# A change to a kernel

A Trainium2 kernel in raw Bass. Each change is traced through the code before it is run; then its result is given, and at the end why.

## The inputs

The reference program's inputs, by name, type and shape:

~~~text
x: float32 [8, 256, 256]
ctx_768: float32 [8, 120, 192]
L0_xattn_W_proj: float32 [192, 256]
L0_xattn_b_proj: float32 [256]
L0_xattn_g_state: float32 [256]
L0_xattn_beta_state: float32 [256]
L0_xattn_g_input: float32 [256]
L0_xattn_beta_input: float32 [256]
L0_xattn_g_out: float32 [256]
L0_xattn_beta_out: float32 [256]
L0_xattn_W_u: float32 [512, 256]
L0_xattn_b_u: float32 [256]
L0_xattn_W_r: float32 [512, 256]
L0_xattn_b_r: float32 [256]
L0_xattn_W_n: float32 [512, 256]
L0_xattn_b_n: float32 [256]
L1_xattn_ln1_g: float32 [256]
L1_xattn_ln1_b: float32 [256]
L1_xattn_a1_Wq: float32 [256, 1024]
L1_xattn_a1_Wk: float32 [256, 1024]
L1_xattn_a1_Wv: float32 [256, 1024]
L1_xattn_a1_Wo: float32 [1024, 256]
L1_xattn_a1_bo: float32 [256]
L1_xattn_ln2_g: float32 [256]
L1_xattn_ln2_b: float32 [256]
L1_xattn_a2_Wq: float32 [256, 1024]
L1_xattn_a2_Wk: float32 [192, 1024]
L1_xattn_a2_Wv: float32 [192, 1024]
L1_xattn_a2_Wo: float32 [1024, 256]
L1_xattn_a2_bo: float32 [256]
L1_xattn_ln3_g: float32 [256]
L1_xattn_ln3_b: float32 [256]
L1_xattn_ff_Wp: float32 [256, 2048]
L1_xattn_ff_bp: float32 [2048]
L1_xattn_ff_Wo: float32 [1024, 256]
L1_xattn_ff_bo: float32 [256]
~~~

## The kernel

This version passes the check below. Parts that the changes do not touch are left out, as marked.

~~~python
from collections import namedtuple
from contextlib import ExitStack
import concourse.bass as bass
from concourse import mybir
F32 = mybir.dt.float32
F32R = mybir.dt.float32r
ALU = mybir.AluOpType
ACT = mybir.ActivationFunctionType
AX = mybir.AxisListType
B, S, D = 8, 256, 256
SC, DC = 120, 192
HEADS, DH = 16, 64
PAIRS = HEADS // 2
FF = 1024
KT = D // 128
NT = S // 128
EPS = 1e-5
L0B = 2
L0T = L0B * NT
# ... lines 20 to 26 stand in the diff
         "L1_xattn_ln3_g", "L1_xattn_ln3_b"]
NPC = KT * len(PCOLS) + 2 * FF // 128
ROWS = ["L0_xattn_b_proj", "L0_xattn_g_out", "L0_xattn_beta_out", "L1_xattn_a1_bo", "L1_xattn_a2_bo", "L1_xattn_ff_bo"]
# ... lines 30 to 33 left out
KTILES = {"L0_xattn_W_proj": 2, "L0_xattn_W_r": 4, "L0_xattn_W_u": 4, "L0_xattn_W_n": 4,
          "L1_xattn_a1_Wq": 2, "L1_xattn_a1_Wk": 2, "L1_xattn_a1_Wv": 2, "L1_xattn_a1_Wo": PAIRS,
          "L1_xattn_a2_Wq": 2, "L1_xattn_a2_Wk": 2, "L1_xattn_a2_Wv": 2, "L1_xattn_a2_Wo": PAIRS,
          "L1_xattn_ff_Wp": 2, "L1_xattn_ff_Wo": FF // 128}
NCOL = {w: D if w.startswith("L0") or w.endswith("Wo") else 2 * FF if w.endswith("Wp") else HEADS * DH for w in KTILES}
# ... lines 39 to 46 left out
Unit = namedtuple("Unit", "src at width half scaled")
# ... lines 48 to 50 left out
def columns(name, half):
# ... lines 52 to 54 left out
    return Unit(((c, half * HALF, HALF, 0, False), (c + 1, half * HALF, HALF, HALF, twice)),
                AT[name], 2 * CH, half, name.endswith("Wq"))
# ... lines 57 to 65 left out
Phase = namedtuple("Phase", "n cols gamma beta bias wo")
A1 = Phase(1, S, "L1_xattn_ln1_g", "L1_xattn_ln1_b", "L1_xattn_a1_bo", "L1_xattn_a1_Wo")
A2 = Phase(2, SC, "L1_xattn_ln2_g", "L1_xattn_ln2_b", "L1_xattn_a2_bo", "L1_xattn_a2_Wo")
FFN = Phase(3, 0, "L1_xattn_ln3_g", "L1_xattn_ln3_b", "L1_xattn_ff_bo", "L1_xattn_ff_Wo")
STEPS = 2 * B * PAIRS
def phase_of(b):
    return (A1, A2, FFN)[b // B]
def products_until(b, g):
    if b < B:
        return PAIRS * b + g + 1
    return PAIRS * B + 6 * (b - B) + (2, 2, 3, 3, 5, 5, 6, 6)[g]
def key_product(b, c):
    return PAIRS * B + 6 * (b - B) + (1, 4)[c]
def query_product(b, c):
    return PAIRS * B + 6 * (b - B) + (2, 3, 5, 6)[c]
# ... lines 81 to 86 left out
def build(nc, x, ctx_p, weights, params, rows, ident_in, x1_dram, x2_dram, x3_dram, out):
    es = ExitStack()
    with es:
        def sb(name, shape, dt=F32, where=es):
            return where.enter_context(nc.sbuf_tensor(name, shape, dt))
        def sem(name):
            return es.enter_context(nc.semaphore(name))
        WH = sb("w_hi", [128, 8 * CH], F32R)
        WL = sb("w_lo", [128, 8 * CH], F32R)
# ... lines 96 to 98 left out
        ident = sb("ident", [128, 128])
# ... lines 100 to 157 left out
            rb0 = sb("l0_rows_bc", [128, 3, D], where=l0)
            x1o = sb("l0_out", [128, L0T, D], where=l0)
        with ExitStack() as l1:
            cin = sb("ctx_in", [SC, D], where=l1)
            ch = sb("cT_hi", [128, KT, SC], F32R, where=l1)
            cl = sb("cT_lo", [128, SC], F32R, where=l1)
            xb = sb("x_plus_bias", [128, 2, NT, D], where=l1)
            negmax = sb("negmax", [128, 2, NT, 2], where=l1)
            expsum = sb("expsum", [128, 2, NT, 2], where=l1)
            rs = sb("rsum", [128, 2, NT * 2], where=l1)
# ... lines 168 to 183 stand in the diff
            hf = xhat
            hh = sb("hT_hi", [128, 2, KT, S], F32R, where=l1)
            hl = sb("hT_lo", [128, 2, KT, S], F32R, where=l1)
            mv1 = sb("mean_var_h", [128, NT, 2], where=l1)
            st61 = sb("bn6_h", [128, NT, 6], where=l1)
            rstd1 = sb("rstd_h", [128, NT], where=l1)
# ... lines 190 to 195 left out
        bank = [es.enter_context(nc.psum_tensor(f"bank{i}", [128, 512], F32)) for i in range(8)]
# ... lines 197 to 200 left out
        zeros_ready = sem("zeros_ready")
# ... lines 202 to 204 left out
        z = {n: sem("l0_" + n) for n in (
            "x_in0", "x_in1", "c_in0", "c_in1", "rows_in", "xT", "cT", "xT_full", "xT_hi", "xT_split", "cT_hi", "cT_split", "stats",
            "rstd", "xhat", "tokT", "tok", "tokT_hi", "tokT_split", "tok_full", "tok_hi", "tok_split", "scores",
            "negmax", "exp", "pT", "pT_hi", "pT_split", "routed", "rstats", "rrstd", "rhat", "psT", "ps_full",
            "ps_hi", "ps_split", "inT", "in_full", "in_hi", "in_split", "gate_r", "tanh_r", "rps", "rps_hi",
            "rps_split", "gate_u", "tanh_u", "kept", "gate_n", "cand", "new_step", "new", "new_tok", "ostats", "orstd",
            "ohat", "scaled", "out", "stored")}
# ... lines 212 to 221 stand in the diff
            a = AT[name] + kt * NCOL[name] + lo_col
            return WH[:, a:a + n], WL[:, a:a + n]
        def load_weights(sp, first, last):
            for n in range(first, last):
                if n >= STAGES:
                    sp.wait_ge(w_ready, n - STAGES + 1)
                for c, col, width, at, twice in UNITS[n].src:
                    dst, src, done = stage[:, n % STAGES, at:at + width], weights[c][:, col:col + width], staged[n % STAGES]
                    if twice:
                        sp.dma_start(dst[0:RC, :], src[0:RC, :]).then_inc(done, 16)
                        sp.dma_start(dst[RC:2 * RC, :], src[0:RC, :]).then_inc(done, 16)
                    else:
                        sp.dma_start(dst, src).then_inc(done, 16)
        def unit_of(buf, n):
            u = UNITS[n]
            part = buf[:, u.at:u.at + u.width].rearrange("p (a n) -> p a n", a=2)
            return part[:, :, u.half * HALF:(u.half + 1) * HALF]
        def weights_hi(act, n):
            act.wait_ge(staged[n % STAGES], staged_until(n))
            src, dst = stage[:, n % STAGES, :].rearrange("p (a n) -> p a n", a=2), unit_of(WH, n)
            if UNITS[n].scaled:
                nc.scalar.mul(dst, src, DH ** -0.5).then_inc(w_hi_ready, 1)
            else:
                nc.scalar.copy(dst, src).then_inc(w_hi_ready, 1)
        def weights_lo(dve, n):
            dve.wait_ge(staged[n % STAGES], staged_until(n))
            dve.wait_ge(w_hi_ready, n + 1)
            src, dst, hi = stage[:, n % STAGES, :].rearrange("p (a n) -> p a n", a=2), unit_of(WL, n), unit_of(WH, n).bitcast(F32)
            if UNITS[n].scaled:
                nc.vector.scalar_tensor_tensor(out=dst, in0=src, scalar=DH ** -0.5, in1=hi,
                                               op0=ALU.mult, op1=ALU.subtract).then_inc(w_ready, 1)
            else:
                nc.vector.tensor_tensor(dst, src, hi, ALU.subtract).then_inc(w_ready, 1)
        def v_bank(b, c):
            if b == 0 and c in (0, 2):
                return bank[(4, 0, 3)[c]]
            return bank[7 if b < B or c == 0 else 3]
        def v_rows(b):
# ... lines 260 to 268 stand in the diff
            return bank[4][:, :].rearrange("p (k n) -> p k n", k=KT)[:, :, 0:L0B * SC]
        def c_bank(b):
            return bank[4 if b == B else 7]
# ... lines 272 to 275 left out
        def k_src(b, c, e):
            return k_bank(b, c)[e * DH:(e + 1) * DH, 0:4 * SC].rearrange("p (g n) -> p g n", g=4)
        def k_dst(buf, c, e):
            return buf[e * DH:(e + 1) * DH, 4 * c:4 * c + 4, e * SC:(e + 1) * SC]
# ... lines 280 to 287 left out
        def score_bank(G, e):
            return bank[(2 * G + e) % 3 if G < STEPS // 2 else G % 3]
        def scores_at(G, e, t):
            if G < STEPS // 2:
                return score_bank(G, e)[:, t * S:(t + 1) * S]
            return score_bank(G, e)[:, t * S + e * SC:t * S + (e + 1) * SC]
        def cols_of(G):
            return S if G < STEPS // 2 else SC
# ... lines 296 to 299 left out
        def _(sp):
            for a in (z, y):
                sp.sem_inc(a["stored"], 16)
            def batches(dram, first, n):
                return dram[bass.ds(first, n), :, :].rearrange("b (t p) d -> p (b t) d", p=128)
            def load_x(it):
                if it >= 2:
                    sp.wait_ge(z["xT"], it - 1)
                    sp.wait_ge(z["xhat"], it - 1)
                sp.dma_start(x0[:, it % 2, :, :], batches(x, it * L0B, L0B)).then_inc(z[f"x_in{it % 2}"], 16)
            def load_c(it):
                if it >= 2:
                    sp.wait_ge(z["cT"], it - 1)
                csrc = ctx_p[bass.ds(it * L0B, L0B), :, :].rearrange("b s d -> s b d")
                sp.dma_start(c0[:, it % 2, :, 0:DC], csrc[:, :, 0:DC]).then_inc(z[f"c_in{it % 2}"], 16)
                sp.dma_start(c0[:, it % 2, :, DC:D], csrc[:, :, 128:DC]).then_inc(z[f"c_in{it % 2}"], 16)
            def store_first(it):
                sp.wait_ge(z["out"], it + 1)
                sp.dma_start(batches(x1_dram, it * L0B, L0B), x1o[:, :, :]).then_inc(z["stored"], 16)
            load_c(0)
            sp.dma_start(ident[:, :], ident_in).then_inc(consts_in, 16)
            load_x(0)
            sp.dma_start(pp[:, :], params).then_inc(consts_in, 16)
            load_weights(sp, 0, 1)
            for i in range(len(ROWS)):
                sp.dma_start(row(ROWS[i]), rows[i:i + 1, :].partition_broadcast(128)).then_inc(z["rows_in"], 16)
            load_weights(sp, 1, STAGES)
            load_x(1)
            load_c(1)
            load_weights(sp, STAGES, 12 - STAGES)
# ... lines 330 to 333 left out
            load_weights(sp, 12 - STAGES, 12)
            source = (x1_dram, x2_dram, x3_dram)
            result = (x2_dram, x3_dram, out)
            def load(b):
                if b >= 1:
                    sp.wait_ge(y["xb"], b)
                    sp.wait_ge(y["xhat"], b * NT)
                if b >= B:
                    sp.wait_ge(y["stored"], 16 * (b - B + 2))
                sp.dma_start(xin[:, :, :], batches(source[b // B], b % B, 1)).then_inc(y["in"], 16)
            def load_context(b):
                if b > B:
                    sp.wait_ge(y["cT"], b - B)
                csrc = ctx_p[bass.ds(b - B, 1), :, :].rearrange("b s d -> (b s) d")
                sp.dma_start(cin[:, 0:DC], csrc[:, 0:DC]).then_inc(y["c_in"], 16)
                sp.dma_start(cin[:, DC:D], csrc[:, 128:DC]).then_inc(y["c_in"], 16)
# ... lines 350 to 355 stand in the diff
            sp.wait_ge(z["xhat"], NI)
            sp.wait_ge(z["xT"], NI)
            load_context(B)
# ... lines 359 to 381 stand in the diff
            nc.gpsimd.memset(neg_half[:, :], -0.5).then_inc(neg_half_ready, 1)
            pool.wait_ge(neg_half_ready, 1)
            def scale_and_shift(inv, var, shift, nm, stats, done, it):
# ... lines 385 to 387 left out
                nc.gpsimd.tensor_tensor(shift[:, :], nm[:, :], inv[:, :], ALU.mult).then_inc(done, 1)
            def state_scale(it):
                scale_and_shift(rstdx, vx, nmrx, negmx, z["stats"], z["rstd"], it)
            def full_xT(it):
# ... lines 392 to 394 left out
                nc.gpsimd.tensor_tensor(xTf[:, it % 2, :, :], xTh[:, :, :].bitcast(F32), xTl[:, :, :].bitcast(F32),
                                        ALU.add).then_inc(z["xT_full"], 1)
            def gain_out(it):
# ... lines 398 to 400 left out
                for t in range(L0T):
                    last = nc.gpsimd.tensor_tensor(x1o[:, t, :], x1o[:, t, :], row("L0_xattn_g_out"), ALU.mult)
                last.then_inc(z["scaled"], 1)
                pool.wait_ge(z["scaled"], it + 1)
                for t in range(L0T):
                    last = nc.gpsimd.tensor_tensor(x1o[:, t, :], x1o[:, t, :], row("L0_xattn_beta_out"), ALU.add)
# ... lines 407 to 411 left out
            def first_layer(it):
                front = it + 1 < NI
# ... lines 414 to 418 left out
                if front:
                    if it + 1 == LAST:
                        inverse_std(0)
# ... lines 422 to 432 stand in the diff
                pool.wait_ge(y["stats"], (b + 1) * 3 * NT)
                nc.gpsimd.tensor_tensor(rstd1[:, :], mv1[:, :, 1], neg_half[:, 0:NT], ALU.pow
                                        ).then_inc(y["rstd"], 1)
            def add_bias(b):
                pool.wait_ge(y["in"], (b + 1) * 16)
                if b >= 2:
                    pool.wait_ge(y["out"], b - 1)
# ... lines 440 to 462 stand in the diff
                    add_bias(b + 1)
                if G >= 1:
                    split_o(G - 1)
            def first_constants():
                nc.gpsimd.memset(ones[:, :], 1.0).then_inc(neg_half_ready, 1)
# ... lines 468 to 471 left out
            for it in range(NI):
                first_layer(it)
            first_constants()
            out_scale(LAST)
            step(0)
            gain_out(LAST)
            for G in range(1, STEPS):
                step(G)
            for b in range(2 * B, 3 * B):
                if b == 2 * B:
                    split_o(STEPS - 1)
# ... lines 483 to 486 left out
        def _(act):
# ... lines 488 to 491 left out
            def hi_xT(it):
# ... lines 493 to 495 left out
                for kt in range(KT):
                    nc.scalar.copy(xTh[:, kt, :], bank[(5, 0)[kt]][:, :]).then_inc(z["xT_hi"], 1)
            def hi_context(it):
                act.wait_ge(z["cT"], it + 1)
                nc.scalar.copy(cTh[:, :, :], first_c()).then_inc(z["cT_hi"], 1)
# ... lines 501 to 506 left out
            def hi_tokens(it):
                act.wait_ge(z["tok_full"], it + 1)
                nc.scalar.copy(tkh[:, :, :], tkf[:, :, :]).then_inc(z["tok_hi"], 1)
# ... lines 510 to 515 left out
            def hi_pT(it):
                act.wait_ge(z["pT"], it + 1)
                nc.scalar.copy(pTh0[:, :], bank[2][0:SC, :]).then_inc(z["pT_hi"], 1)
            def state_gains(it):
# ... lines 520 to 524 left out
                for kt in range(KT):
                    act.wait_ge(z["ps_full"], KT * it + kt + 1)
                    nc.scalar.copy(psh[:, kt, :], psf[:, kt, :]).then_inc(z["ps_hi"], 1)
            def routed_gains(it):
# ... lines 529 to 533 left out
                for kt in range(KT):
                    act.wait_ge(z["in_full"], KT * it + kt + 1)
                    nc.scalar.copy(inh[:, kt, :], inf[:, kt, :]).then_inc(z["in_hi"], 1)
# ... lines 537 to 550 left out
            def normalise_out(it):
                act.wait_ge(z["orstd"], 2 * (it + 1))
                act.wait_ge(z["stored"], 16 * (it + 1))
# ... lines 554 to 557 left out
            def reset_tanh(it):
# ... lines 559 to 562 left out
                for m in range(KT):
                    act.wait_ge(z["rps"], it * KT + m + 1)
# ... lines 565 to 575 left out
            def first_layer(it):
# ... lines 577 to 591 left out
                if it + 2 < NI:
# ... lines 593 to 595 left out
            def last_group():
                prepare(0)
                routed_gains(LAST)
                act.wait_ge(z["xT_full"], NI)
                round_self(0, 0)
                reset_tanh(LAST)
                weights_hi(act, 8)
                round_context(B)
                update_tanh(LAST)
                candidate_tanh(LAST)
                normalise_out(LAST - 1)
            def prepare(b):
                act.wait_ge(y["h_full"], (b + 1) * KT)
                nc.scalar.copy(hh[:, b % 2, :, :], hf[:, :, :]).then_inc(y["h_hi"], 1)
            def round_context(b):
                act.wait_ge(y["cT"], b - B + 1)
                nc.scalar.copy(ch[:, :, :], c_src(b)).then_inc(y["cT_hi"], 1)
            def softmax_pair(G):
                cols = cols_of(G)
                for e in range(2):
                    act.wait_ge(y["negmax"], 2 * G + e + 1)
                    for t in range(NT):
                        last = nc.scalar.activation(p[:, G % 2, e, t * cols:(t + 1) * cols],
                                                    scores_at(G, e, t), ACT.Exp,
                                                    bias=negmax[:, G % 2, t, e:e + 1],
                                                    accum_out=expsum[:, G % 2, t, e:e + 1])
                    last.then_inc(y["exp"], 1)
            def round_pT(G):
                r, n = (128, NT * S) if cols_of(G) == S else (SC, S)
# ... lines 625 to 633 stand in the diff
            def round_keys(b, c):
                act.wait_ge(y["qk"], key_product(b, c))
                for e in range(2):
                    last = nc.scalar.copy(k_dst(kdh, c, e), k_src(b, c, e))
                last.then_inc(y["qk_hi"], 1)
            def round_queries(b, c):
                act.wait_ge(y["qk"], query_product(b, c))
# ... lines 641 to 647 stand in the diff
                if i == 4:
                    round_values(b, 1)
                if i == 5:
# ... lines 651 to 671 left out
                    weights_hi(act, 9 + i // 2)
                if turn and i <= 2:
                    weights_hi(act, 12 + i)
# ... lines 675 to 681 stand in the diff
                if i == 4 and more:
                    round_context(b + 1)
                if i == 5 and more:
# ... lines 685 to 688 left out
                if G + 1 < STEPS:
# ... lines 690 to 699 left out
                    round_queries(b + 1, i - 5)
                if b == B and i in (3, 4):
                    act.wait_ge(y["wo"], B)
# ... lines 703 to 709 stand in the diff
                    act.wait_ge(y["up"], it * 8 + j + 1)
                    if 8 * it + j >= 2:
                        act.wait_ge(y["glu"], it * 8 + j - 1)
                    nc.scalar.activation(gl[:, j % 2, :], bank[j % 4][:, S:2 * S], ACT.Gelu,
                                         bias=pp[:, NPC - 8 + j:NPC - 7 + j]).then_inc(y["gelu"], 1)
# ... lines 715 to 721 stand in the diff
                    prepare(b + 1)
            def round_f(it, j):
                act.wait_ge(y["glu"], it * 8 + j + 1)
                if it >= 1:
                    act.wait_ge(y["down"], 8 * (it - 1) + j + 1)
                nc.scalar.copy(fh[:, j, :], fu[:, j % 2, :]).then_inc(y["f_hi"], 1)
# ... lines 728 to 741 left out
            for it in range(LAST):
# ... lines 743 to 750 left out
            normalise_out(LAST)
            for G in range(1, STEPS // 2):
                step_self(G)
            for G in range(STEPS // 2, STEPS):
# ... lines 755 to 758 left out
        def _(dve):
            dve.wait_ge(consts_in, 16 * 2)
            def statistics(src, dst, n, sm, base):
# ... lines 762 to 765 left out
                for t in range(n):
                    nc.vector.bn_aggr(dst[:, t, :], st61[:, t, :]).then_inc(sm, 1)
                dve.wait_ge(sm, base + 2 * n)
                for t in range(n):
                    nc.vector.tensor_scalar(dst[:, t, 1:2], dst[:, t, 1:2], EPS, None, ALU.add).then_inc(sm, 1)
            def normalise(dst, src, stat, inv, n, done):
                for t in range(n):
                    nc.vector.tensor_scalar(dst(t), src(t), stat[:, t, 0:1], inv[:, t:t + 1],
                                            ALU.subtract, ALU.mult).then_inc(done, 1)
            steps = 0
            def moments(src, dst):
# ... lines 777 to 782 left out
                for t in range(L0T):
                    last = nc.vector.bn_aggr(dst[:, t, :], st6[:, t, :])
# ... lines 785 to 787 left out
            def state_stats(it):
# ... lines 789 to 793 left out
                nc.vector.tensor_scalar(vx[:, :], mvx[:, :, 1], EPS, None, ALU.add).then_inc(z["stats"], 1)
# ... lines 795 to 812 left out
            def full_tokens(it):
# ... lines 814 to 816 left out
                nc.vector.tensor_tensor(tkf[:, :, :], bank[4][0:SC, :].rearrange("p (b n) -> p b n", b=L0B),
                                        row("L0_xattn_b_proj")[0:SC].unsqueeze(1).broadcast_to([SC, L0B, D]),
                                        ALU.add).then_inc(z["tok_full"], 1)
# ... lines 820 to 823 left out
            def max_first(it):
# ... lines 825 to 828 left out
                nc.vector.tensor_scalar(nms0[:, :], nm0[:, :], D ** -0.5, None, ALU.mult).then_inc(z["negmax"], 1)
            def lo_pT(it):
                dve.wait_ge(z["pT_hi"], it + 1)
# ... lines 832 to 845 left out
            def routed_stats(it):
# ... lines 847 to 855 left out
                nc.vector.tensor_tensor(ve2[:, :], mv2[:, :, 1], e2[:, :], ALU.add).then_inc(z["rstats"], 1)
            def out_stats(it):
# ... lines 858 to 862 left out
                nc.vector.tensor_scalar(ve[:, :], mv[:, :, 1], 4.0 * EPS, None, ALU.add).then_inc(z["ostats"], 1)
            def reset_product(it):
                for m in range(KT):
                    dve.wait_ge(z["tanh_r"], it * KT + m + 1)
                    nc.vector.scalar_tensor_tensor(out=tr[:, m, :], in0=tr[:, m, :], scalar=1.0, in1=psf[:, m, :],
                                                   op0=ALU.add, op1=ALU.mult).then_inc(z["rps"], 1)
# ... lines 869 to 881 left out
            def new_state(it):
                nonlocal steps
                dve.wait_ge(z["kept"], it + 1)
                for m in range(KT):
                    dve.wait_ge(z["cand"], it * KT + m + 1)
                    nc.vector.scalar_tensor_tensor(out=cand[:, m, :], in0=tu[:, m, :], scalar=1.0, in1=cand[:, m, :],
                                                   op0=ALU.add, op1=ALU.mult).then_inc(z["new_step"], 1)
# ... lines 889 to 892 left out
            def first_layer(it):
# ... lines 894 to 914 left out
                if it + 2 < NI:
# ... lines 916 to 920 left out
            def last_group():
                prepare_lo(0)
                lo_routed(LAST)
                self_low(0, 0)
                reset_product(LAST)
                lo_reset(LAST)
                weights_lo(dve, 8)
                context_low(B)
                out_stats(LAST - 1)
                kept_state(LAST)
                new_state(LAST)
# ... lines 932 to 937 left out
            def prepare_full(b, bk):
                dve.wait_ge(y["hT"], b + 1)
                for kt in range(KT):
                    nc.vector.tensor_scalar(hf[:, kt, :], bank[bk][:, kt * S:(kt + 1) * S],
                                            pcol(phase_of(b).gamma, kt), pcol(phase_of(b).beta, kt), ALU.mult, ALU.add
# ... lines 943 to 952 left out
            def row_max(G):
                dve.wait_ge(y["scores"], G + 1)
                if cols_of(G) == S:
# ... lines 956 to 959 left out
                else:
                    nc.vector.tensor_reduce(
                        negmax[:, G % 2, :, :],
                        score_bank(G, 0)[:, :].rearrange("p (t n) -> p t n", t=NT)[:, :, 0:2 * SC]
                        .rearrange("p t (e n) -> p t e n", e=2), AX.X, ALU.max, negate=True
# ... lines 965 to 971 stand in the diff
                for e in range(2):
                    dve.wait_ge(y["pT_hi"], 2 * G + e + 1)
# ... lines 974 to 984 stand in the diff
                if b == 0:
                    dve.wait_ge(z["stored"], 16 * (NI + 1))
                if b < 2 * B:
                    dve.wait_ge(y["wo"], b + 1)
                else:
                    dve.wait_ge(y["down"], 8 * (b - 2 * B + 1))
                for t in range(NT):
                    acc = bank[7][:, t * D:(t + 1) * D] if b < 2 * B else bank[7 - t][:, 0:D]
                    last = nc.vector.tensor_tensor(xo[:, t, :], acc, xb[:, b % 2, t, :], ALU.add)
# ... lines 994 to 1004 left out
            def queries_low(b, c):
                dve.wait_ge(y["qk_hi"], query_product(b, c))
                nc.vector.tensor_tensor(qkl[:, 2 * c:2 * c + 2, 0, :], q_src(b, c),
                                        qkh[:, 2 * c:2 * c + 2, 0, :].bitcast(F32),
# ... lines 1009 to 1015 stand in the diff
                turn = b == B - 1
                inverse_sums(G)
# ... lines 1018 to 1051 left out
                    weights_lo(dve, 12 + i)
                if turn and i >= 5:
                    weights_lo(dve, 10 + i)
# ... lines 1055 to 1061 stand in the diff
                inverse_sums(G)
                if G + 1 < STEPS:
                    row_max(G + 1)
# ... lines 1065 to 1089 left out
                if b == B and i == 0:
                    zero_keys(1, G)
                if b == B and i in (3, 4):
# ... lines 1093 to 1099 stand in the diff
                    nc.vector.memset(k_[0:DH, 4 * c:4 * c + 4, SC:2 * SC].bitcast(F32), 0.0)
                    last = nc.vector.memset(k_[DH:128, 4 * c:4 * c + 4, 0:SC].bitcast(F32), 0.0)
                last.then_inc(zeros_ready, 1)
# ... lines 1103 to 1106 left out
            def feed_forward(b):
                it = b - 2 * B
                for j in range(FF // 128):
                    dve.wait_ge(y["gelu"], it * 8 + j + 1)
                    if 8 * it + j >= 2:
                        dve.wait_ge(y["f_lo"], it * 8 + j - 1)
                    nc.vector.scalar_tensor_tensor(out=fu[:, j % 2, :], in0=bank[j % 4][:, 0:S],
                                                   scalar=pp[:, NPC - 16 + j:NPC - 15 + j], in1=gl[:, j % 2, :],
                                                   op0=ALU.add, op1=ALU.mult).then_inc(y["glu"], 1)
# ... lines 1116 to 1122 stand in the diff
                    if b + 1 < 3 * B:
                        if j == 3:
                            prepare_stats(b + 1)
# ... lines 1126 to 1148 left out
            for it in range(LAST):
# ... lines 1150 to 1156 left out
            out_stats(LAST)
            for G in range(STEPS // 2):
                step_self(G)
            for G in range(STEPS // 2, STEPS):
# ... lines 1161 to 1164 left out
        def _(pe):
            def product(dst, terms):
                n = len(terms)
                for i, ((lh, ll), (rh, rl)) in enumerate(terms):
                    nc.tensor.matmul(dst, lh, rh, start=(i == 0), stop=False)
                    nc.tensor.matmul(dst, lh, rl, start=False, stop=False)
                    last = nc.tensor.matmul(dst, ll, rh, start=False, stop=(i == n - 1))
                return last
            pe.wait_ge(consts_in, 16 * 2)
            def context_product(dst, w, x, weights_stay):
                (wh0, wl0), (wh1, wl1), (xh0, xl0, x1) = *w, x
                pairs = ((wh0, xh0), (wh0, xl0), (wl0, xh0), (wh1, x1), (wl1, x1))
                for i, (a, c) in enumerate(pairs):
                    last = nc.tensor.matmul(dst, *((a, c) if weights_stay else (c, a)), start=(i == 0), stop=(i == 4))
# ... lines 1179 to 1223 left out
            def first_pT(it):
# ... lines 1225 to 1227 left out
                last.then_inc(z["pT"], 1)
# ... lines 1229 to 1257 left out
            def new_T(it):
                pe.wait_ge(z["new"], KT * (it + 1))
                pe.wait_ge(z["in_full"], KT * min(it + 2, NI))
# ... lines 1261 to 1274 left out
            def first_layer(it):
# ... lines 1276 to 1289 left out
                if it + 2 < NI:
                    first_cT(it + 2)
                gate_n_reset(it)
                if it + 2 < NI:
# ... lines 1294 to 1318 left out
            def last_group():
                gate_r_state(LAST)
                prepare(0, 4)
                gate_u_state()
                routed_T(LAST)
                project_self(0, 0)
                gate_r_routed(LAST)
                pe.wait_ge(y["h_full"], KT)
                context(B)
                new_T(LAST - 1)
                gate_u_routed()
                gate_n_routed(LAST)
                gate_n_reset(LAST)
            def prepare(b, bk):
                pe.wait_ge(y["xhat"], NT * (b + 1))
                for t in range(NT):
                    for kt in range(KT):
                        last = nc.tensor.transpose(bank[bk][:, kt * S + t * 128:kt * S + (t + 1) * 128],
                                                   xhat[:, t, kt * 128:(kt + 1) * 128], ident[:, :])
                last.then_inc(y["hT"], 1)
            def context(b):
                pe.wait_ge(y["c_in"], 32 * (b - B + 1))
                for kt in range(KT):
                    last = nc.tensor.transpose(c_bank(b)[:, kt * 256:kt * 256 + SC], cin[:, kt * 128:(kt + 1) * 128],
                                               ident[0:SC, 0:SC])
                last.then_inc(y["cT"], 1)
            def scores(G):
                b, g = divmod(G, PAIRS)
                if G == 0:
                    pe.wait_ge(z["tanh_u"], KT * NI)
                    pe.wait_ge(z["ohat"], LAST)
                if 1 <= G < STEPS // 2:
                    pe.wait_ge(y["exp"], 2 * G - 1)
                if G >= STEPS // 2:
# ... lines 1353 to 1359 stand in the diff
                        for n, (lhs, rhs) in enumerate(((qkh, qkh), (qkh, qkl), (qkl, qkh))):
                            for e in range(2):
                                pr = slice(e * DH, (e + 1) * DH)
                                last = nc.tensor.matmul(score_bank(G, e)[:, t * S:(t + 1) * S],
                                                        lhs[pr, g, 0, tt], rhs[pr, g, 1, :],
                                                        start=(n == 0), stop=(n == 2))
                    else:
                        last = product(score_bank(G, 0)[:, t * S:t * S + 2 * SC],
                                       [((qkh[:, g, 0, tt], qkl[:, g, 0, tt]), (kdh[:, g, :], kdl[:, g, :]))])
                last.then_inc(y["scores"], 1)
            def transpose_p(G):
                cols = cols_of(G)
                for e in range(2):
                    pe.wait_ge(y["exp"], 2 * G + e + 1)
                    if G == 0 and e == 0:
                        pe.wait_ge(y["v_lo"], value_product(0, 0))
                    if G == 0 and e == 1:
                        pe.wait_ge(y["qk_lo"], products_until(0, 2))
                    if G >= 1:
                        pe.wait_ge(y["pT_lo"], 2 * G + e - 1)
                    for t in range(NT):
                        for j in range(NT if cols == S else 1):
                            n = min(cols, 128)
                            last = nc.tensor.transpose(bank[4 + e][0:n, j * S + t * 128:j * S + (t + 1) * 128],
                                                       p[:, G % 2, e, t * cols + j * 128:t * cols + j * 128 + n],
                                                       ident[:, :])
                    last.then_inc(y["pT"], 1)
# ... lines 1387 to 1410 stand in the diff
                        pe.wait_ge(y["h_full"], KT * (b + 2))
                    else:
                        pe.wait_ge(y["v_lo"], values_until(b + 1, 0))
                    if b % B == 0:
                        pe.wait_ge(w_ready, 12 if b == 0 else 20)
                for g in range(first, last_g):
                    pe.wait_ge(y["o_lo"], b * PAIRS + g + 1)
                    for t in range(NT):
                        tt = slice(t * 128, (t + 1) * 128)
                        wh, wl = wcols(phase_of(b).wo, g, 0, D)
                        dst = bank[7][:, t * D:(t + 1) * D]
                        nc.tensor.matmul(dst, oh[:, g, tt], wh, start=(g == 0 and t == 0), stop=False)
                        nc.tensor.matmul(dst, oh[:, g, tt], wl, start=False, stop=False)
                        last = nc.tensor.matmul(dst, ol[:, g, tt], wh, start=False,
                                                stop=(g == PAIRS - 1 and t == NT - 1))
                if last_g == PAIRS:
                    last.then_inc(y["wo"], 1)
            def hidden(b):
                return [(hh[:, b % 2, kt, :], hl[:, b % 2, kt, :]) for kt in range(KT)]
            def project_self(b, g):
# ... lines 1431 to 1433 left out
                elif b == 0 and g == 2:
                    pe.wait_ge(z["tanh_u"], KT * NI)
                elif b == 0 and g == 3:
                    pe.wait_ge(y["v_lo"], value_product(0, 2))
                else:
                    pe.wait_ge(y["qk_lo"], PAIRS * b + g)
                h = hidden(b)
                for i, w in enumerate((A1W + "q", A1W + "k")):
                    last = product(qk_bank(b, g)[:, i * S:(i + 1) * S],
                                   [(wcols(w, kt, g * 128, 128), h[kt]) for kt in range(KT)])
                last.then_inc(y["qk"], 1)
            def project_values(b, c):
                if b == 0 and c == 0:
                    pe.wait_ge(y["cT_lo"], 1)
                elif b == 0 and c == 2:
                    pe.wait_ge(z["ohat"], LAST)
                else:
                    pe.wait_ge(y["v_lo"], value_product(b, c) - 1)
                if b < B:
# ... lines 1453 to 1456 left out
                    tt = slice(c // 2 * 128, (c // 2 + 1) * 128)
# ... lines 1458 to 1465 left out
                dst = v_bank(b, c)[0:v_rows(b), :]
                if b < B:
                    last = product(dst, list(zip(left, w)))
                else:
                    last = context_product(dst, w, (ch[:, 0, :], cl[:, :], ch[:, 1, :]), False)
# ... lines 1471 to 1482 left out
            def project_queries(b, c):
                pe.wait_ge(y["h_split"], b + 1)
                if c == 0:
                    pe.wait_ge(y["v_lo"], values_until(b - 1, 7))
# ... lines 1487 to 1495 left out
            def step_self(G):
# ... lines 1497 to 1514 left out
                if i == 2:
                    if b == 0:
                        pe.wait_ge(z["ohat"], NI)
# ... lines 1518 to 1564 left out
            def feed_forward(b):
# ... lines 1566 to 1569 left out
                for j in range(FF // 128):
                    if 8 * it + j >= 4:
                        pe.wait_ge(y["glu"], it * 8 + j - 3)
# ... lines 1573 to 1576 left out
                    last.then_inc(y["up"], 1)
# ... lines 1578 to 1590 left out
            def down(it, j):
                pe.wait_ge(y["f_lo"], it * 8 + j + 1)
                for t in range(NT):
                    tt = slice(t * 128, (t + 1) * 128)
                    wh, wl = wcols("L1_xattn_ff_Wo", j, 0, D)
                    dst = bank[7 - t][:, 0:D]
# ... lines 1597 to 1627 left out
def kernel(**inputs):
# ... lines 1629 to 1634 left out
    def tiles(w):
# ... lines 1636 to 1661 left out
    mid = [nc.dram_tensor(f"x{i}_dram", (B, S, D), _mybir.dt.float32, kind="Internal").ap() for i in (1, 2, 3)]
# ... lines 1663 to 1665 left out
~~~

## The check

Each version is built for the chip and then run in the instruction-level simulator with its race detector on. The run must end, and the outputs must be finite and agree with the reference within bounds. A version can fail by a data race, a semaphore race, a deadlock, NaN or inf, wrong values, a read of memory that it has not written, or a refusal by the build. The simulator fills memory that was never written with NaN and refuses most reads of bytes that still belong to an earlier tile.

## Change 1, to the kernel above

~~~diff
--- before.py
+++ after.py
@@ -20,7 +20,8 @@
 CH = 1024
 STAGES = 4
 RC = DC - 128
-VW = 3 * DH
+VW = 2 * DH
+DEEP = 4
 PCOLS = ["L0_xattn_g_state", "L0_xattn_beta_state", "L0_xattn_g_input", "L0_xattn_beta_input",
          "L0_xattn_b_u", "L0_xattn_b_r", "L0_xattn_b_n", "L0_xattn_b_proj",
          "L1_xattn_ln1_g", "L1_xattn_ln1_b", "L1_xattn_ln2_g", "L1_xattn_ln2_b",
@@ -168,16 +169,17 @@
             ones = sb("ones", [128, S], where=l1)
             qkh = sb("qkT_hi", [128, PAIRS, 2, S], F32R, where=l1)
             qkl = sb("qkT_lo", [128, PAIRS, 2, S], F32R, where=l1)
-            vh = sb("v_hi", [128, NT, PAIRS * VW], F32R, where=l1)
-            vl = sb("v_lo", [128, NT, PAIRS * VW], F32R, where=l1)
+            vv = sb("v_hi_lo", [128, NT, HEADS * VW], F32R, where=l1)
             p = sb("p", [128, 2, 2, NT * S], where=l1)
             pTh = sb("pT_hi", [128, 2, 2, NT * S], F32R, where=l1)
             pTl = sb("pT_lo", [128, 2, 2, NT * S], F32R, where=l1)
-            rsw = sb("rsum_wide", [128, 2, NT, 2 * DH], where=l1)
-            rT = sb("rsumT", [128, S], where=l1)
-            of = sb("oT", [128, S], where=l1)
             oh = sb("oT_hi", [128, PAIRS, S], F32R, where=l1)
             ol = sb("oT_lo", [128, PAIRS, S], F32R, where=l1)
+            rT = sb("rsumT", [128, DEEP, S], where=l1)
+            of = sb("oT", [128, DEEP, S], where=l1)
+            ob = sb("oT_low_values", [128, S], where=l1)
+            on = sb("oT_scaled", [128, S], where=l1)
+            pad = sb("l1_spare", [128, 512], where=l1)
             xo = sb("x_out", [128, NT, D], where=l1)
             xin = sb("x_in", [128, NT, D], where=l1)
             xhat = sb("xhat", [128, NT, D], where=l1)
@@ -212,10 +214,13 @@
         y = {n: sem("l1_" + n) for n in (
             "in", "xb", "stats", "rstd", "xhat", "hT", "h_full", "h_hi", "h_split", "out", "stored", "c_in", "cT",
             "cT_hi", "cT_lo", "qk", "qk_hi", "qk_lo", "v", "v_hi", "v_lo", "scores", "negmax", "exp", "rsum",
-            "rsum_wide", "pT", "pT_hi", "pT_lo", "o", "rT_copied", "o_norm", "o_hi", "o_lo", "wo", "up", "gelu", "glu",
+            "rsum_row0", "rsum_row1", "rT0", "rT1", "pT", "pT_hi", "pT_lo", "o", "o_low", "o_sum", "o_norm", "o_hi", "o_lo", "wo", "up", "gelu", "glu",
             "f_hi", "f_lo", "down")}
         NI = B // L0B
         LAST = NI - 1
+        sums_dram = nc.dram_tensor("rsums_dram", (DEEP, 2, S), F32, kind="Internal").ap()
+        def spread_until(G):
+            return y[f"rT{G % 2}"], 32 * (G // 2 + 1)
         def out_banks(it):
             return (6, 7) if it == LAST else (1, 3)
         def wcols(name, kt, lo_col, n):
@@ -260,9 +265,10 @@
             return 128 if b < B else SC
         def v_src(b, c):
             return v_bank(b, c)[0:v_rows(b), :].rearrange("p (g e d) -> p g e d", g=4, e=2)
-        def v_dst(buf, b, c):
-            half = slice(c % 2 * 4 * VW, (c % 2 + 1) * 4 * VW)
-            return buf[0:v_rows(b), c // 2, half].rearrange("p (g s d) -> p g s d", g=4, s=3)[:, :, 0:3:2, :]
+        def v_dst(b, c, low):
+            part = vv[0:v_rows(b), c // 2, c % 2 * 4 * 2 * VW:(c % 2 + 1) * 4 * 2 * VW]
+            part = part.rearrange("p (g s d) -> p g s d", g=4, s=4)
+            return part[:, :, 1:3, :] if low else part[:, :, 0:4:3, :]
         def first_c():
             return bank[4][:, :].rearrange("p (k n) -> p k n", k=KT)[:, :, 0:L0B * SC]
         def first_tokT():
@@ -350,6 +356,21 @@
             def store(b):
                 sp.wait_ge(y["out"], b + 1)
                 sp.dma_start(batches(result[b // B], b % B, 1), xo[:, :, :]).then_inc(y["stored"], 16)
+            def send_sums(G):
+                sp.wait_ge(y["rsum"], G + 1)
+                if G >= DEEP:
+                    sp.wait_ge(*spread_until(G - DEEP))
+                sp.dma_start(sums_dram[G % DEEP, :, :].rearrange("e (q t) -> q e t", t=NT),
+                             rs[:, G % 2, :].rearrange("q (e t) -> q e t", e=2)).then_inc(y[f"rsum_row{G % 2}"], 16)
+            def spread_sums(G):
+                sp.wait_ge(y[f"rsum_row{G % 2}"], 16 * (G // 2 + 1))
+                if G >= 2:
+                    sp.wait_ge(*spread_until(G - 2))
+                if G >= DEEP:
+                    sp.wait_ge(y["o_norm"], G - DEEP + 1)
+                for e in range(2):
+                    sp.dma_start(rT[e * DH:(e + 1) * DH, G % DEEP, :],
+                                 sums_dram[G % DEEP, e:e + 1, :].partition_broadcast(DH)).then_inc(y[f"rT{G % 2}"], 16)
             store_first(0)
             sp.wait_ge(z["stored"], 16 * 2)
             load(0)
@@ -359,23 +380,35 @@
             store_first(1)
             load(1)
             store_first(2)
-            store_first(3)
-            sp.wait_ge(z["stored"], 16 * (NI + 1))
-            load(2)
-            for b in range(3 * B):
-                if b + 3 < 3 * B:
-                    load(b + 3)
+            for G in range(STEPS):
+                b, i = divmod(G, PAIRS)
+                send_sums(G)
+                if G >= 1:
+                    spread_sums(G - 1)
+                if G == 1:
+                    store_first(LAST)
+                if G == 3:
+                    sp.wait_ge(z["stored"], 16 * (NI + 1))
+                if i == 3 and b >= 1:
+                    store(b - 1)
+                if i == 4:
+                    load(b + 2)
+                if i == 5 and B < b + 2 < 2 * B:
+                    load_context(b + 2)
+                if b == 1 and i < 4:
+                    load_weights(sp, 12 + i, 13 + i)
+                if b == B - 1 and 2 <= i < 6:
+                    load_weights(sp, 14 + i, 15 + i)
+                if b == B + 1 and i < 4:
+                    load_weights(sp, 20 + i, 21 + i)
+                if b == 2 * B - 1 and i >= 6:
+                    load_weights(sp, 18 + i, 19 + i)
+            spread_sums(STEPS - 1)
+            store(2 * B - 1)
+            for b in range(2 * B, 3 * B):
+                if b + 2 < 3 * B:
+                    load(b + 2)
                 store(b)
-                if B < b + 3 < 2 * B:
-                    load_context(b + 3)
-                if b == 0:
-                    load_weights(sp, 12, 16)
-                if b == 6:
-                    load_weights(sp, 16, 20)
-                if b == 8:
-                    load_weights(sp, 20, 24)
-                if b == 14:
-                    load_weights(sp, 24, 26)
             sp.wait_ge(y["stored"], 16 * (3 * B + 1))
         @block.gpsimd
         def _(pool):
@@ -422,11 +455,6 @@
                     routed_scale(it + 1)
                 if it == LAST:
                     add_bias(0)
-                    pool.wait_ge(z["rps"], KT * NI)
-                    for v_ in (vh, vl):
-                        for pr in range(PAIRS):
-                            last = nc.gpsimd.memset(v_[:, :, pr * VW + DH:pr * VW + 2 * DH].bitcast(F32), 0.0)
-                    last.then_inc(zeros_ready, 1)
                 if it >= 1:
                     gain_out(it - 1)
             def inverse_std(b):
@@ -440,23 +468,22 @@
                 nc.gpsimd.tensor_tensor(xb[:, b % 2, :, :], xin[:, :, :],
                                         row(phase_of(b).bias).unsqueeze(1).broadcast_to([128, NT, D]),
                                         ALU.add).then_inc(y["xb"], 1)
-            def widen_sums(G):
-                pool.wait_ge(y["rsum"], G + 1)
-                nc.gpsimd.tensor_tensor(rsw[:, G % 2, :, :].rearrange("p t (e d) -> p (t e) d", e=2),
-                                        rs[:, G % 2, :].unsqueeze(2).broadcast_to([128, NT * 2, DH]),
-                                        ones[:, :].rearrange("p (n d) -> p n d", d=DH), ALU.mult
-                                        ).then_inc(y["rsum_wide"], 1)
             def split_o(G):
+                pool.wait_ge(y["o_sum"], G + 1)
+                pool.wait_ge(*spread_until(G))
+                if G >= 1:
+                    pool.wait_ge(y["o_lo"], G)
+                nc.gpsimd.tensor_tensor(on[:, :].rearrange("p (t q) -> p t q", t=NT),
+                                        of[:, G % DEEP, :].rearrange("p (t q) -> p t q", t=NT),
+                                        rT[:, G % DEEP, :].rearrange("p (q t) -> p t q", t=NT),
+                                        ALU.mult).then_inc(y["o_norm"], 1)
                 pool.wait_ge(y["o_norm"], G + 1)
-                if G == PAIRS // 2:
-                    pool.wait_ge(z["stored"], 16 * (NI + 1))
-                nc.gpsimd.tensor_tensor(oh[:, G % PAIRS, :], of[:, :], ones[:, :], ALU.mult).then_inc(y["o_hi"], 1)
+                nc.gpsimd.tensor_tensor(oh[:, G % PAIRS, :], on[:, :], ones[:, :], ALU.mult).then_inc(y["o_hi"], 1)
                 pool.wait_ge(y["o_hi"], G + 1)
-                nc.gpsimd.tensor_tensor(ol[:, G % PAIRS, :], of[:, :], oh[:, G % PAIRS, :].bitcast(F32),
+                nc.gpsimd.tensor_tensor(ol[:, G % PAIRS, :], on[:, :], oh[:, G % PAIRS, :].bitcast(F32),
                                         ALU.subtract).then_inc(y["o_lo"], 1)
             def step(G):
                 b, i = divmod(G, PAIRS)
-                widen_sums(G)
                 if i == 0:
                     inverse_std(b + 1)
                 if i == 3:
@@ -625,9 +652,12 @@
                 for e in range(2):
                     act.wait_ge(y["pT"], 2 * G + e + 1)
                     nc.scalar.copy(pTh[0:r, G % 2, e, 0:n], bank[4 + e][0:r, 0:n]).then_inc(y["pT_hi"], 1)
-            def copy_rT(G):
+            def copy_low_values(G):
                 act.wait_ge(y["o"], G + 1)
-                nc.scalar.copy(rT[:, :], bank[6][:, S:2 * S]).then_inc(y["rT_copied"], 1)
+                if G >= 1:
+                    act.wait_ge(y["o_sum"], G)
+                nc.scalar.copy(ob[0:DH, :], bank[6][DH:128, 0:S])
+                nc.scalar.copy(ob[DH:128, :], bank[6][0:DH, S:2 * S]).then_inc(y["o_low"], 1)
             def round_self(b, g):
                 act.wait_ge(y["qk"], products_until(b, g))
                 nc.scalar.copy(qkh[:, g, :, :], qk_src(b, g)).then_inc(y["qk_hi"], 1)
@@ -641,7 +671,7 @@
                 nc.scalar.copy(qkh[:, 2 * c:2 * c + 2, 0, :], q_src(b, c)).then_inc(y["qk_hi"], 1)
             def round_values(b, c):
                 act.wait_ge(y["v"], value_product(b, c))
-                nc.scalar.copy(v_dst(vh, b, c), v_src(b, c)).then_inc(y["v_hi"], 1)
+                nc.scalar.copy(v_dst(b, c, False), v_src(b, c)).then_inc(y["v_hi"], 1)
             def step_self(G):
                 b, i = divmod(G, PAIRS)
                 turn = b == B - 1
@@ -675,7 +705,7 @@
                 if turn and i >= 5:
                     weights_hi(act, 10 + i)
                 if G >= 1:
-                    copy_rT(G - 1)
+                    copy_low_values(G - 1)
             def step_cross(G):
                 b, i = divmod(G, PAIRS)
                 more = b + 1 < 2 * B
@@ -703,7 +733,7 @@
                     weights_hi(act, 15 + i)
                 if not more and i >= 3:
                     weights_hi(act, 17 + i)
-                copy_rT(G - 1)
+                copy_low_values(G - 1)
             def feed_forward(b):
                 it = b - 2 * B
                 for j in range(FF // 128):
@@ -715,7 +745,7 @@
                     if j >= 1:
                         round_f(it, j - 1)
                     if j == 1 and it == 0:
-                        copy_rT(STEPS - 1)
+                        copy_low_values(STEPS - 1)
                         weights_hi(act, 25)
                 round_f(it, FF // 128 - 1)
                 if b + 1 < 3 * B:
@@ -965,7 +995,10 @@
                     ).then_inc(y["negmax"], 2)
             def inverse_sums(G):
                 dve.wait_ge(y["exp"], 2 * G + 2)
-                nc.vector.reciprocal(rs[:, G % 2, :], expsum[:, G % 2, :, :].rearrange("p t e -> p (t e)")
+                if G >= 2:
+                    dve.wait_ge(y[f"rsum_row{G % 2}"], 16 * (G // 2))
+                nc.vector.reciprocal(rs[:, G % 2, :].rearrange("p (e t) -> p e t", e=2),
+                                     expsum[:, G % 2, :, :].rearrange("p t e -> p e t")
                                      ).then_inc(y["rsum"], 1)
             def pT_low(G):
                 r, n = (128, NT * S) if cols_of(G) == S else (SC, S)
@@ -974,11 +1007,13 @@
                     nc.vector.tensor_tensor(pTl[0:r, G % 2, e, 0:n], bank[4 + e][0:r, 0:n],
                                             pTh[0:r, G % 2, e, 0:n].bitcast(F32),
                                             ALU.subtract).then_inc(y["pT_lo"], 1)
-            def normalise_o(G):
-                dve.wait_ge(y["rT_copied"], G + 1)
-                if G >= 1:
-                    dve.wait_ge(y["o_lo"], G)
-                nc.vector.tensor_tensor(of[:, :], bank[6][:, 0:S], rT[:, :], ALU.mult).then_inc(y["o_norm"], 1)
+            def add_low_values(G):
+                dve.wait_ge(y["o_low"], G + 1)
+                if G >= DEEP:
+                    dve.wait_ge(y["o_norm"], G - DEEP + 1)
+                nc.vector.tensor_tensor(of[0:DH, G % DEEP, :], bank[6][0:DH, 0:S], ob[0:DH, :], ALU.add)
+                nc.vector.tensor_tensor(of[DH:128, G % DEEP, :], bank[6][DH:128, S:2 * S], ob[DH:128, :], ALU.add
+                                        ).then_inc(y["o_sum"], 1)
             def residual(b):
                 dve.wait_ge(y["xb"], b + 1)
                 dve.wait_ge(y["stored"], 16 * (b + 1))
@@ -1009,7 +1044,7 @@
                                         ALU.subtract).then_inc(y["qk_lo"], 1)
             def values_low(b, c):
                 dve.wait_ge(y["v_hi"], value_product(b, c))
-                nc.vector.tensor_tensor(v_dst(vl, b, c), v_src(b, c), v_dst(vh, b, c).bitcast(F32),
+                nc.vector.tensor_tensor(v_dst(b, c, True), v_src(b, c), v_dst(b, c, False).bitcast(F32),
                                         ALU.subtract).then_inc(y["v_lo"], 1)
             def step_self(G):
                 b, i = divmod(G, PAIRS)
@@ -1055,7 +1090,7 @@
                 if turn and i == 4:
                     zero_keys(0, G)
                 if G >= 1:
-                    normalise_o(G - 1)
+                    add_low_values(G - 1)
             def step_cross(G):
                 b, i = divmod(G, PAIRS)
                 more = b + 1 < 2 * B
@@ -1093,7 +1128,7 @@
                     weights_lo(dve, 15 + i)
                 if not more and i >= 3:
                     weights_lo(dve, 17 + i)
-                normalise_o(G - 1)
+                add_low_values(G - 1)
             def zero_keys(c, read):
                 dve.wait_ge(y["scores"], read)
                 for k_ in (kdh, kdl):
@@ -1116,7 +1151,7 @@
                     if j >= 1:
                         f_low(it, j - 1)
                     if it == 0 and j == 1:
-                        normalise_o(STEPS - 1)
+                        add_low_values(STEPS - 1)
                         weights_lo(dve, 25)
                     if it == 0 and j == 3:
                         residual(b - 1)
@@ -1353,7 +1388,7 @@
                     pe.wait_ge(y["exp"], max(STEPS, 2 * G - 4))
                 pe.wait_ge(y["qk_lo"], products_until(b, g))
                 if b == B and g in (0, 4):
-                    pe.wait_ge(zeros_ready, 2 + g // 4)
+                    pe.wait_ge(zeros_ready, 1 + g // 4)
                 for t in range(NT):
                     tt = slice(t * 128, (t + 1) * 128)
                     if b < B:
@@ -1387,24 +1422,21 @@
             def weighted_values(G):
                 b, g = divmod(G, PAIRS)
                 cols = cols_of(G)
-                r = min(cols, 128)
-                pe.wait_ge(y["rsum_wide"], G + 1)
+                r, tiles = min(cols, 128), NT if cols == S else 1
                 if G == 0:
-                    pe.wait_ge(zeros_ready, 1)
                     pe.wait_ge(z["ohat"], NI)
                 if G >= 1:
-                    pe.wait_ge(y["o_norm"], G)
-                for t in range(NT):
-                    nc.tensor.transpose(bank[6][:, S + t * 128:S + (t + 1) * 128], rsw[:, G % 2, t, :], ident[:, :])
-                terms = []
-                for e in range(2):
-                    for j in range(NT if cols == S else 1):
-                        vc = slice(g * VW + e * DH, g * VW + e * DH + 128)
-                        pc = slice(j * S, (j + 1) * S)
-                        terms.append(((vh[0:r, j, vc], vl[0:r, j, vc]), (pTh[0:r, G % 2, e, pc], pTl[0:r, G % 2, e, pc])))
+                    pe.wait_ge(y["o_sum"], G)
                 pe.wait_ge(y["pT_lo"], 2 * G + 2)
                 pe.wait_ge(y["v_lo"], values_until(b, g))
-                product(bank[6][:, 0:S], terms).then_inc(y["o"], 1)
+                for e in range(2):
+                    dst = bank[6][:, e * S:(e + 1) * S]
+                    for j in range(tiles):
+                        vs = vv[0:r, j, (2 * g + e) * VW:(2 * g + e + 1) * VW]
+                        pc = slice(j * S, (j + 1) * S)
+                        nc.tensor.matmul(dst, vs, pTh[0:r, G % 2, e, pc], start=(j == 0), stop=False)
+                        last = nc.tensor.matmul(dst, vs, pTl[0:r, G % 2, e, pc], start=False, stop=(j == tiles - 1))
+                last.then_inc(y["o"], 1)
             def project_out(b, first, last_g):
                 if first == 0:
                     if b == 2 * B - 1:
~~~

### Trace

1. Hunks in order.
- `VW` goes from 192 to 128; `DEEP = 4` is new.
- `vh`/`vl` merge into `vv`; `rsw` is removed; `rT` and `of` become four slots; `ob`, `on`, `pad` are new; `oh`/`ol` move ahead of `rT`.
- Semaphores `rsum_row0/1`, `rT0/1`, `o_low`, `o_sum` replace `rsum_wide`, `rT_copied`; `sums_dram` is new.
- `v_dst` picks slots 0,3 (hi) or 1,2 (lo).
- SP gains `send_sums` and `spread_sums`, and its main loop is rewritten per G.
- Pool loses the zero memset, `widen_sums` and the wait `if G == PAIRS // 2: pool.wait_ge(z["stored"], ...)`.
- ACT: `copy_low_values`. DVE: `add_low_values`, with a new `inverse_sums` order and wait. PE: `zeros_ready` counts and `weighted_values`.

2. Values. Head e=0 has columns [hi, lo] and head e=1 has [lo, hi]. `dst = bank[6][:, e*S:(e+1)*S]` therefore holds hi0 on partitions 0–63 and lo0 on 64–127, mirrored for e=1. `ob[0:DH]` takes `bank[6][DH:128, 0:S]`, and `of[0:DH]` adds partitions 0–63 to it; the other half is symmetric. The second head's `start` clears only the bits of bank 6, not its data, as the Trainium skill's PSUM page says, and head 0's group has ended. The arithmetic closes.

3. Sums layout. `rs` is written as (e t); the DMA places element q,t at q*2+t in row e; the Pool reads `"p (q t) -> p t q"` against `of` as (t q). They match, and `partition_broadcast(DH)` fills 64 partitions per head.

4. Semaphores of the round trip. Could `rT0` at 32 be met by mixed increments? spread(2) first waits `spread_until(0)` = 32, so G=0's two DMAs land before G=2's are issued. send(4) waits that same 32 before overwriting slot 0. `rsum_row0`: spread(0) waits 16 at G=1, before send(2). DVE at G=2 waits 16*(2//2)=16, so send(0) has read `rs` slot 0. At G=127, spread(126) waits 16*64, and spread(127) runs after the loop. No threshold is ambiguous.

5. New slots. spread(4) waits `o_norm` 1, and `add_low_values(4)` waits the same, so slot 0 has been read. `on` is rewritten after `o_lo` ≥ G. `ob` is rewritten after `o_sum` ≥ G. PE overwrites bank 6 after `o_sum` ≥ G. These reuse chains hold among the new buffers.

6. Deadlock. split_o(G-1) needs spread(G-1), which follows send(G) and so rsum G+1. The removed `widen_sums(G)` made Pool wait for the same value before `split_o(G-1)`, so that reach is unchanged. `store(b-1)` at i=3 waits out ≥ b, which Pool also awaits in `add_bias(b+1)` at i=3. Weights: at b=7, i=5, load 19 needs w_ready 16, unit 15, which DVE splits at i=5; send(61) and spread(60) have already been issued. At b=15, i=6, load 24 needs 21, unit 20 from i=3. `load(2)` at b=0, i=4 follows stored 80. No cycle appears in the printed lines.

7. `zeros_ready`: with the memset gone, `zero_keys` gives 1 and 2, and PE waits 1+g//4 = 1, 2. That agrees.

8. Addresses within the l1 stack. The l0 stack is released before l1 opens, so l1 tensors lie over l0 tensors. Let V be the start of `vh`/`vv`. Old: vh 0–12288, vl –24576, p –32768, pTh –40960, pTl –49152, rsw –51200, rT –52224, of –53248, oh –61440, ol –69632, then xo 69632–71680 and xin from 71680. New: vv –16384, p –24576, pTh –32768, pTl –40960, oh –49152, ol –57344, rT –61440, of –65536, ob 65536–66560, on –67584, pad –69632. Everything from `xo` on stays in place.

9. What did the removed wait on z stored = 80 guard? `x1o` is the last printed l0 tensor, 4*256*4 = 4096 bytes, preceded by `rb0`, 3072 bytes. It is still written in layer 1 by `normalise_out(LAST)` and `gain_out(LAST)`, then read by `store_first(LAST)`. Besides SP's wait before `load(2)`, two old lines wait for that store: split_o at G=4, and `if b == 0: dve.wait_ge(z["stored"], 16 * (NI + 1))` before `xo` is written. The allocation sizes ahead of `rb0` are left out, so the exact offset is inferred from these waits. `load(0)` fills `xin` before the last group is stored, so `x1o` ends by 71680 at the latest. If the `xo` wait is needed, x1o starts between 65536 and 67584. If only the G=4 wait is needed, its 4096 bytes lie at oh slots 4–7 (57344) or ol slots 4–7 (65536).

10. Test each place against the new map. Start 67584: `rb0` is 64512–67584, and if its rows stand in list order, g_out is 65536–66560, exactly `ob`, and beta_out is exactly `on`. Starts between 65536 and 67584: `ob` meets x1o or the last rows of `rb0`. Start 65536: `ob` lies on x1o itself. Start 57344: rT lies on x1o, and spread(0) writes it at G=1 before `store_first(LAST)` is even issued. Every placement that makes an old wait necessary leaves an early new write on live layer-0 bytes.

11. Is that early write ordered? `copy_low_values(0)` runs in ACT's step 1 and waits only `y["o"]` ≥ 1. PE's `weighted_values(0)` waits z ohat NI, pT_lo and v_lo. Pool runs `step(0)`, then `gain_out(LAST)`, which reads `row("L0_xattn_g_out")` and `row("L0_xattn_beta_out")` and rewrites x1o; only then comes step(1). Normalisation being finished (ohat) precedes both sides but does not order them. The overview page says that the engines synchronise only through semaphores. `o_low` flows from ACT onward and never back from gain_out. `store_first(LAST)` waits z out, after gain_out, and nothing on ACT waits for that store before G=1's copy.

12. Could Pool's own order save it? `on` and the old `ol` are written by Pool after gain_out on the same queue. `ob` is written by ACT, so queue order gives nothing. The old code put only Pool writes in these bytes, from G=4 on, behind the store wait. Hidden ACT lines in step 1 might hold a wait on Pool, but none is printed.

13. Weighing. Arithmetic and round-trip semaphores hold. The fault met first is the unordered ACT write of `ob` at G=1 (or the rT DMA) over layer-0 rows or `x1o` still used by gain_out(LAST) and its store, now that the z stored wait is gone. The address rests on inference, so some chance of passing remains; the forecast is a data race.

Verdict before the run: it fails with a data race (chance of passing: 36 in 100).

### Result

The version read memory that it had not written, or went out of bounds.

~~~text
RuntimeError: Attempt to read data for sbuf tensor l0_rows_bc (id: 63) accessed memory that's potentially conflicting with
  - oT_low_values (line 92, 
~~~

## Trying a fix

Step 11 found it: the refused read of `l0_rows_bc`, likely by `gain_out(LAST)`, meets ACT's early `oT_low_values`; the message is cut after "line 92". Step 8's map shows the cure: `oh`/`ol` return to their former bytes, and step 9's `z["stored"]` wait returns before slot 4.

~~~diff
--- before.py
+++ after.py
@@ -174,6 +174,4 @@
             pTh = sb("pT_hi", [128, 2, 2, NT * S], F32R, where=l1)
             pTl = sb("pT_lo", [128, 2, 2, NT * S], F32R, where=l1)
-            oh = sb("oT_hi", [128, PAIRS, S], F32R, where=l1)
-            ol = sb("oT_lo", [128, PAIRS, S], F32R, where=l1)
             rT = sb("rsumT", [128, DEEP, S], where=l1)
             of = sb("oT", [128, DEEP, S], where=l1)
@@ -181,4 +179,6 @@
             on = sb("oT_scaled", [128, S], where=l1)
             pad = sb("l1_spare", [128, 512], where=l1)
+            oh = sb("oT_hi", [128, PAIRS, S], F32R, where=l1)
+            ol = sb("oT_lo", [128, PAIRS, S], F32R, where=l1)
             xo = sb("x_out", [128, NT, D], where=l1)
             xin = sb("x_in", [128, NT, D], where=l1)
@@ -479,4 +479,6 @@
                                         ALU.mult).then_inc(y["o_norm"], 1)
                 pool.wait_ge(y["o_norm"], G + 1)
+                if G == PAIRS // 2:
+                    pool.wait_ge(z["stored"], 16 * (NI + 1))
                 nc.gpsimd.tensor_tensor(oh[:, G % PAIRS, :], on[:, :], ones[:, :], ALU.mult).then_inc(y["o_hi"], 1)
                 pool.wait_ge(y["o_hi"], G + 1)
~~~

`rT`, `of`, `ob`, `on` and `pad` now fill 40960 to 53248, so `oh` and `ol` keep the old 53248 to 69632 and the total is unchanged. Over the rows only Pool writes, after `gain_out(LAST)`; slots 4 to 7 follow the store, which SP issues at G=1, so no cycle appears. The risk is an unprinted layer-0 tensor under `rT` or `ob`, or a second fault hidden so far. A pass is likelier than not. Chance of passing: 77 in 100.

The patched version passed the check.

The patched version passed; it was not run on a chip. Moving `oh` and `ol` cures the overlap, and takes `of` off the layer-0 rows too. The restored wait only repeats an order already there: SP waits for stored 80 at G=3, before `spread_sums(4)`, for which `split_o(4)` waits. No run tested the restored wait alone. The cut message does not name the reading line; `gain_out(LAST)` is the only printed read of a layer-0 row that is not ordered before ACT's write. The change keeps its paths and `pad`, giving up only its placement of `oh` and `ol` and the wait's removal.

## Why change 1 failed

The deciding rule comes from the code and the architecture page: engines synchronise only through semaphores, so reused bytes need an order from the last old read to the new write. Before the change, Pool's own waits, the one for z stored = 80 among them, gave the row reads that order, ahead of its writes to slot 4 of `ol`. A chip could be harmed too: a row overwritten first would scale or shift layer-0 output by attention values.

The trace in hindsight. Steps 10 and 11 found the overlap and the missing order. Step 13 forecast the wrong outcome: it took the fault for a race report, without asking what the check does when a tensor's bytes have been taken over before its read. The check's own text names a refused read, of bytes that still belong to another tile, as well as the data race, so a refusal was the competing outcome.

Step 13 also blamed the missing wait, "now that the z stored wait is gone". That wait stood on Pool at G=4 and could not have held ACT's write at G=1. Placement is the cause.

The alternative "(or the rT DMA)" falls away. For `rb0` to meet `ob`, `x1o` must start above V+65536 and `rb0` above V+62464, while `rT` ends at V+61440. The starts at 57344 and 65536 in step 10 are excluded likewise. The patched version puts `rT` at V+40960.

To carry over. When tensors of a later stack are moved, resized or added over a released one, recompute the offsets and check, for each engine or DMA that now writes the old bytes, that a wait or an explicit drain puts that write after the last old read or write. If none does, weigh a refused read of overwritten bytes beside a race report.
